# A change to a kernel

A Trainium2 kernel in raw Bass. Each change is traced through the code before it is run; then its result is given, and at the end why.

## The inputs

From the reference program:

~~~python
kernel_name = 'mk_decoder_preln_d1_seqx_r2_4d5424'
~~~

The reference program's inputs, by name, type and shape:

~~~text
x: float32 [4, 1024, 512]
ctx_1024: float32 [4, 64, 512]
L0_attn_W_qkv: float32 [512, 3072]
L0_attn_W_out: float32 [1024, 512]
L0_xattn_Wq: float32 [512, 512]
L0_xattn_Wk: float32 [512, 512]
L0_xattn_Wv: float32 [512, 512]
L0_xattn_Wo: float32 [512, 512]
L0_xattn_bo: float32 [512]
L0_xattn_Wbeta: float32 [16, 512]
L0_xattn_bbeta: float32 [16]
L0_xattn_Walpha: float32 [16, 512]
L0_xattn_balpha: float32 [16]
L0_xattn_gq: float32 [32]
L0_xattn_bq: float32 [32]
L0_xattn_gk: float32 [32]
L0_xattn_bk: float32 [32]
L0_ffn_router_w: float32 [512, 8]
L0_ffn_router_b: float32 [8]
L0_ffn_we_gate: float32 [8, 512, 512]
L0_ffn_we_up: float32 [8, 512, 512]
L0_ffn_we_down: float32 [8, 512, 512]
~~~

## The kernel

This version passes the check below. Parts that the changes do not touch are left out, as marked.

~~~python
from contextlib import ExitStack
import concourse.bass as bass
from concourse import mybir
import numpy as np
F32 = mybir.dt.float32
F32R = mybir.dt.float32r
BF16 = mybir.dt.bfloat16
I32 = mybir.dt.int32
U32 = mybir.dt.uint32
ALU = mybir.AluOpType
ACT = mybir.ActivationFunctionType
AXX = mybir.AxisListType.X
P = 128
B, T, D = 4, 1024, 512
TOK = B * T
NT = TOK // P
ET = D // P
H, HD = 16, 64
SCALE = HD ** -0.5
assert SCALE == 0.125
GH = 4
G = H // GH
QT = T // P
GW = 3 * GH * HD
WCOLS = ET * GW
XH, XD = 16, 32
TC = 64
CT = B * TC // P
NE = 8
BLK = 256
REG = TOK + BLK
NBLK = (2 * TOK) // BLK + NE - 1
NTAB = NBLK + 3
EPS = 1e-5
EPS_NORM = 1e-12
HW = D + 4
C_TOK, C_TOP, C_GAP = D, D + 1, D + 2
CREDIT = 2
MASKED = -1e30
def program(nc, io):
    dram = {}
    def scratch(name, shape, dt):
        dram[name] = nc.dram_tensor("scr_" + name, shape, dt).ap()
        return dram[name]
# ... lines 45 to 51 stand in the diff
    scratch("hs", (NE * REG + BLK, HW), F32)
    with ExitStack() as keep:
        scan = {
            "k2": keep.enter_context(nc.sbuf_tensor("scan_k", [P, TC, XD], F32)),
# ... lines 56 to 63 stand in the diff
            "tab": keep.enter_context(nc.sbuf_tensor("tab", [P, 4, NTAB], I32)),
        }
        memory_phase(nc, io, dram, route)
        expert_phase(nc, io, dram, route)
class Room:
# ... lines 69 to 77 left out
    def sb(self, name, shape, dt=F32):
        return self.ctx.enter_context(self.nc.sbuf_tensor(self.name + name, shape, dt))
    def ps(self, name, shape, dt=F32):
        return self.ctx.enter_context(self.nc.psum_tensor(self.name + name, shape, dt))
    def sem(self, name):
        self.sems.append(self.nc.alloc_semaphore(self.name + name))
        return self.sems[-1]
def wait_alone(eng, sem, value, counter):
    eng.wait_ge(sem, value)
    eng.sem_inc(counter, 1)
class Chain:
    def __init__(self, eng, sem, base=0, counter=None):
        self.eng, self.sem, self.base, self.n, self.counter = eng, sem, base, 0, counter
    def do(self, ins):
        ins.then_inc(self.sem, 1)
        self.n += 1
        return self.n
    def sync(self):
        if self.counter is None:
            self.eng.wait_ge(self.sem, self.base + self.n)
        else:
            wait_alone(self.eng, self.sem, self.base + self.n, self.counter)
# ... lines 100 to 110 stand in the diff
        rstd = rm.sb("rstd", [P, 2])
        eps = rm.sb("eps", [P, 1])
# ... lines 113 to 119 stand in the diff
        bk = rm.sb("bk", [P, XD])
        ident = rm.sb("ident", [P, P])
        kx = rm.sb("kx", [P, D])
        sq = rm.sb("sq", [P, D])
        kn = rm.sb("kn", [P, CT, D])
        vn = rm.sb("vn", [P, CT, D])
# ... lines 126 to 131 stand in the diff
        pG = rm.ps("pG", [P, 512])
        pX = [rm.ps(f"pX{i}", [P, 512]) for i in range(2)]
# ... lines 134 to 148 stand in the diff
        s_tr = rm.sem("tr")
        s_trc = rm.sem("trc")
        s_mm = rm.sem("mm")
        s_v = rm.sem("v")
        s_sq = rm.sem("sq")
        s_dve = rm.sem("dve")
        s_kn = rm.sem("kn")
# ... lines 156 to 251 stand in the diff
                for r in range(2):
                    act.wait_ge(s_rt, 2 * c + r + 1)
                    act.activation(st[:, 2 + 2 * r, :], st[:, 1 + 2 * r, :], ACT.Sqrt).then_inc(s_rs, 1)
# ... lines 255 to 274 stand in the diff
                    mm = pe.transpose(pT[c][:, e * P:(e + 1) * P], ctx[:, c, e * P:(e + 1) * P], ident[:, :])
                mm.then_inc(s_tr, 1)
            for c in range(CT):
                pe.wait_ge(s_trc, c + 1)
                if c:
# ... lines 280 to 320 stand in the diff
            def per_head(x):
                return x.unsqueeze(2).broadcast_to([P, XH, XD])
            def per_dim(x):
                return x[:, :].unsqueeze(1).broadcast_to([P, XH, XD])
            for c in range(CT):
# ... lines 326 to 342 left out
                dve.tensor_reduce(st[:, 3, :], heads(sq[:, :]), AXX, ALU.add).then_inc(s_rt, 1)
# ... lines 344 to 346 left out
                dve.tensor_tensor(heads(kn[:, c, :]), heads(kx[:, :]), per_head(st[:, 5, :]),
                                  ALU.mult).then_inc(s_kn, 1)
                dve.wait_ge(s_kn, c + 1)
            for c in range(CT):
# ... lines 351 to 368 stand in the diff
        kl = rm.sb("kl", [P, 2, T], F32R)
        v2 = rm.sb("v2", [P, 2, QT, GH, 2, HD], F32R)
        pb = [rm.sb(f"pb{i}", [P, T // (1 + i)]) for i in range(2)]
# ... lines 372 to 377 left out
        ident = rm.sb("ident", [P, P])
        identb = rm.sb("identb", [P, P], BF16)
        maskb = rm.sb("maskb", [P, P], BF16)
        M = rm.sb("M", [P, XD // 2, XD])
        sp1 = rm.sb("sp1", [P, XD // 2, XD])
        coef = rm.sb("coef", [P, XD // 2])
        S = [rm.ps(f"S{i}", [P, T // (1 + i)]) for i in range(2)]
        PT = [rm.ps(f"PT{i}", [P, 512]) for i in range(2)]
        O = rm.ps("O", [P, 512])
# ... lines 387 to 393 left out
        s_high = rm.sem("high")
        s_wlow = rm.sem("wlow")
        s_xlow = rm.sem("xlow")
        s_zfull = rm.sem("zfull")
        s_zfree = rm.sem("zfree")
        s_rm = rm.sem("rm")
        s_radd = rm.sem("radd")
        s_rhi = rm.sem("rhi")
        s_rot = rm.sem("rot")
# ... lines 403 to 410 left out
        s_pv = rm.sem("pv")
        s_otmp = rm.sem("otmp")
# ... lines 413 to 418 stand in the diff
        NPAIR = U // 2
        ORDER = (7, 0, 6, 1, 5, 2, 4, 3)
        PAIRS = (3, 0, 2, 1)
        TURN = (5, 6, 9, 10)
# ... lines 423 to 456 left out
                    [(i, 1) for i, j in ends(q_steps(u - 3), 4) if j == 3])
        def sums_turn(u):
# ... lines 459 to 464 stand in the diff
            if b is not None:
                zorder.append(("s", b, 0))
# ... lines 467 to 469 left out
        def zbank(z):
            return Z[zi[z] % 2]
        def splits(u):
            n, w = u // GU, u % GU
            out = []
            if n + 1 < NG:
                if w == 2:
                    out.append(("wv", n + 1))
                if w == 7:
                    out.append(("wq", 2 * n + 2))
                if n % G == G - 1 and 8 <= w < 8 + ET:
                    out.append(("x", n // G + 1, w - 8))
# ... lines 482 to 488 stand in the diff
        wcount, xcount = {}, {}
        for p in pieces:
            if p[0] == "x":
                xcount[p] = len(xcount) + 1
# ... lines 493 to 501 left out
        def x_rows(z):
            return (z[1] // (G * GH // 2)) if z[0] == "q" else z[1] // G
        block = rm.ctx.enter_context(nc.Block())
        @block.sync
        def _(sp):
# ... lines 507 to 509 left out
            def stack(hg):
# ... lines 511 to 514 left out
                for r in range(4):
                    sp.dma_start(qs[r * 32:r * 32 + 32, sl, :].bitcast(F32),
                                 rot[sl * 32:sl * 32 + 32, r, :].bitcast(F32)).then_inc(s_stack[sl], 16)
                    for dup in range(2):
                        p0 = dup * 64 + (r % 2) * 32
# ... lines 520 to 522 left out
            def store(k):
# ... lines 524 to 526 left out
                sp.wait_ge(s_ofree, k + 1)
# ... lines 528 to 530 left out
            def store_sums(b):
                sp.wait_ge(s_zfree, zi[("s", b, 0)] + 1)
# ... lines 533 to 540 stand in the diff
                if u % (2 * QT) in (0, QT + 2) and 0 < u < U - QT:
# ... lines 542 to 550 stand in the diff
            gp.wait_ge(s_pool, 1)
            gp.memset(scl[64:P, :], 1.0).then_inc(s_pool, 1)
# ... lines 553 to 555 left out
            def load(k):
                p = pieces[k]
                if k >= 2:
                    q = pieces[k - 2]
                    if q[0] == "x":
                        gp.wait_ge(s_xlow, xcount[q])
# ... lines 562 to 567 stand in the diff
                else:
                    src = io["wv"][p[1] % G]
                gp.dma_start(raw[:, k % 2, :], src).then_inc(s_load[k % 2], 16)
            def low(p):
                k = pidx[p]
                if p[0] != "x":
                    hi, lo = target(p)
                    gp.wait_ge(s_high, k + 1)
                    gp.tensor_tensor(lo, raw[:, k % 2, :], hi.bitcast(F32), ALU.subtract).then_inc(s_wlow, 1)
                if k + 2 < len(pieces):
                    load(k + 2)
            load(0)
            load(1)
            gp.wait_ge(s_pool, 4)
            gp.affine_select(out=identb[:, :], in_=identb[:, :], compare_op=ALU.not_equal, fill=1.0,
# ... lines 583 to 611 stand in the diff
                w = XD // 2
                while w:
                    ch.step(gp.tensor_tensor(sp1[:, :, 0:w], sp1[:, :, 0:w], sp1[:, :, w:2 * w], ALU.add))
# ... lines 615 to 623 left out
            for u in range(U):
                for i, j in ends(q_steps(u - 1), 4):
                    if j % 2:
                        rope_add(i, j // 2)
                for i, c in rope_turn(u):
# ... lines 629 to 634 stand in the diff
                gp.dma_start(dram["mem"][:, :, a * half:(a + 1) * half, :].rearrange("b h i j -> (b h) (i j)"),
                             M[a * 64:(a + 1) * 64, :, :].rearrange("p i j -> p (i j)")).then_inc(s_mem, 16)
            gp.wait_ge(s_mem, 32)
        @block.tensor
        def _(pe):
# ... lines 640 to 643 left out
                pe.matmul(out, lhs(0), rhs(1), start=False, stop=False)
                return pe.matmul(out, lhs(1), rhs(0), start=False, stop=stop)
# ... lines 646 to 654 stand in the diff
                if e == 0:
                    z_ready(("q", i, j))
                mm = split_mm(zbank(("q", i, j))[:, :], lambda k: wq[:, k, e, a * P:(a + 1) * P],
                              lambda k: xT[:, k, e, c * 512:(c + 1) * 512], e == 0, e == ET - 1)
                if e == ET - 1:
                    mm.then_inc(s_zfull, 1)
            def project_v(n, k):
# ... lines 662 to 665 left out
                mm = split_mm(zbank(("v", n, j))[:, tt * 256:(tt + 1) * 256],
# ... lines 667 to 697 left out
            def values(k):
# ... lines 699 to 703 left out
                if k % (GU // 2) == 0:
                    pe.wait_ge(s_zfree, zi[("v", n, 3)] + 1)
                nk = 2 * PAIRS[j] + 2
                for part, ready in ((0, s_pthi), (1, s_ptlo)):
                    pe.wait_ge(ready, done)
                    for kt in range(nk):
                        c0 = P if kt == nk - 1 else 0
                        mm = pe.matmul(O[:, c0:2 * P], v2[:, n % 2, kt, h, :, :].rearrange("p a d -> p (a d)"),
# ... lines 712 to 717 stand in the diff
                q, v = q_steps(u), v_steps(u)
                if q:
                    half = (q[1] + q[2] + 1) // 2
                    for k in range(half, q[2]) if late else range(q[1], half):
                        project(q[0], k)
                if v:
                    half = (v[1] + v[2] + 1) // 2
# ... lines 725 to 733 left out
            for u in range(U + 6):
# ... lines 735 to 737 left out
                if b is not None:
# ... lines 739 to 744 stand in the diff
                fill(u, 1)
                if values_turn(u) is not None:
                    values(values_turn(u))
        @block.scalar
        def _(act):
            act.wait_ge(s_pool, 2)
            act.wait_ge(s_const, 48)
            act.activation(cos[:, :], cos[:, :], ACT.Copy, scale=scl[:, 0:1]).then_inc(s_tab, 1)
            act.activation(sin[:, :], sin[:, :], ACT.Copy, scale=scl[:, 0:1]).then_inc(s_tab, 1)
            def high(p):
                k = pidx[p]
                hi, lo = target(p)
                act.wait_ge(s_load[k % 2], 16 * (k // 2 + 1))
                if p[0] == "x" and p[1]:
                    act.wait_ge(s_zfull, zi[("q", p[1] * G * GH // 2 - 1, 3)] + 1)
                if p[0] == "wq" and p[1]:
                    act.wait_ge(s_zfull, zi[("q", p[1] - 1, 3)] + 1)
                if p[0] == "wv" and p[1]:
                    act.wait_ge(s_zfull, zi[("v", p[1] - 1, 3)] + 1)
                act.activation(hi, raw[:, k % 2, :], ACT.Copy).then_inc(s_high, 1)
            def rope_high(i, c):
                act.wait_ge(s_radd, 4 * i + 2 * c + 2)
                if i:
# ... lines 768 to 774 stand in the diff
                if n >= 2 and j == 0:
                    act.wait_ge(s_pv, (n - 1) * GU // 2)
                act.activation(v2[:, n % 2, 2 * j:2 * j + 2, :, 0, :],
                               zbank(("v", n, j))[:, :].rearrange("p (t h d) -> p t h d", t=2, h=GH),
                               ACT.Copy).then_inc(s_vhi, 1)
            def exps(u):
# ... lines 781 to 783 left out
                cols = (tile_of(u) + 1) * P
                b, col = u // (GU * G), u % (GU * G) // QT * QT + tile_of(u)
                act.activation(pb[u % 2][:, 0:cols], S[u % 2][:, 0:cols], ACT.Exp,
                               bias=nmax[:, u % GU:u % GU + 1], scale=1.0,
                               accum_out=rsum[:, b % 2, col:col + 1]).then_inc(s_exp, 1)
            def part_high(u):
# ... lines 790 to 792 left out
                for s in range(uses[u % QT]):
                    m = min(4, qt + 1 - 4 * s)
                    act.wait_ge(s_ptfull, k + s + 1)
                    act.activation(pt[u % 2][:, 0, 4 * s:4 * s + m, (qt % 2) * P:(qt % 2 + 1) * P],
                                   PT[(k + s) % 2][:, 0:m * P].rearrange("p (k q) -> p k q", k=m),
                                   ACT.Copy).then_inc(s_pthi, 1)
# ... lines 799 to 809 stand in the diff
                if values_turn(u - 1) is not None:
# ... lines 811 to 822 left out
        def _(dve):
            dve.wait_ge(s_tab, 2)
            def x_low(p):
                k = pidx[p]
                hi, lo = target(p)
                dve.wait_ge(s_high, k + 1)
                dve.tensor_tensor(lo, raw[:, k % 2, :], hi.bitcast(F32), ALU.subtract).then_inc(s_xlow, 1)
            def rope_mult(i, j):
                c, a = j // 2, j % 2
                z = ("q", i, j)
                first, second = (cos, sin) if a == 0 else (sin, cos)
                cols = slice(c * 512, (c + 1) * 512)
# ... lines 835 to 842 stand in the diff
                                  zbank(("v", n, j))[:, :].rearrange("p (t h d) -> p t h d", t=2, h=GH),
                                  v2[:, n % 2, 2 * j:2 * j + 2, :, 0, :].bitcast(F32),
                                  ALU.subtract).then_inc(s_zfree, 1)
            def rowmax(u):
                cols = (tile_of(u) + 1) * P
# ... lines 848 to 850 left out
            def part_low(u):
                qt, k = tile_of(u), pt_index(u)
                q = slice((qt % 2) * P, (qt % 2 + 1) * P)
                for s in range(uses[u % QT]):
                    m = min(4, qt + 1 - 4 * s)
                    dve.wait_ge(s_pthi, k + s + 1)
                    dve.tensor_tensor(pt[u % 2][:, 1, 4 * s:4 * s + m, q],
                                      PT[(k + s) % 2][:, 0:m * P].rearrange("p (k q) -> p k q", k=m),
                                      pt[u % 2][:, 0, 4 * s:4 * s + m, q].bitcast(F32),
                                      ALU.subtract).then_inc(s_ptlo, 1)
            def sums(b):
                dve.wait_ge(s_zfull, zi[("s", b, 0)] + 1)
                if b:
                    dve.wait_ge(s_rst, 16 * G * b)
                dve.reciprocal(rT[:, :], zbank(("s", b, 0))[:, 0:P]).then_inc(s_zfree, 1)
            def out_add(k):
                dve.wait_ge(s_otmp, k + 1)
# ... lines 868 to 875 stand in the diff
                v_low(0, j)
            for u in range(U + 6):
                if u < U:
# ... lines 879 to 884 stand in the diff
                    sums(sums_turn(u))
# ... lines 886 to 921 left out
        ident = rm.sb("ident", [P, P])
        zero = rm.sb("zero", [P, BLK // P, HW])
        eps = rm.sb("eps", [P, 1])
# ... lines 925 to 934 left out
        mv = rm.sb("mv", [P, 2, 2])
        sd = rm.sb("sd", [P, 2])
        rs = rm.sb("rs", [P, 2])
# ... lines 938 to 957 left out
        pT = [rm.ps(f"T{i}", [P, 512]) for i in range(2)]
# ... lines 959 to 1036 left out
            def load(r, j):
                t = r * QT + j
                wait_alone(sp, s["ahi"], t - 1 + CR, s["any"])
                wait_alone(sp, s["alo"], t - 1 + CR, s["any"])
                wait_alone(sp, s["x2"], t - 1 + CR, s["any"])
                a = dram["attT"][bass.ds(t, 1), :, :].rearrange("o p (f t) -> p (o f) t", t=P)
                sp.dma_start(att[:, j % 2, :, :], a).then_inc(s[f"attl{j % 2}"], 16)
                d = dram["rinv"].rearrange("h b q p -> h (b q) p")[:, bass.ds(t, 1), :]
                d = d.rearrange("(f a) o p -> a (o f) p", a=2)
                for a in range(2):
                    sp.dma_start(rb[a * 64:(a + 1) * 64, j % 2, :, :],
                                 d[a].partition_broadcast(64)).then_inc(s[f"attl{j % 2}"], 16)
                sp.dma_start(x[:, j % 2, :], io["x"][bass.ds(t * P, P), :]).then_inc(s[f"xl{j % 2}"], 16)
            def step(r, i):
                if i == LAG and here(r, QT):
                    wait_alone(sp, s["mwp"], 4 * (r + 1) + CR, s["any"])
                    load_memory(r + 1)
                if here(r, i + 2):
                    load(r, i + 2)
                if here(r, i - 2):
                    t = r * QT + i - 2
                    wait_alone(sp, s["x3"], t + 1 + CR, s["any"])
                    sp.dma_start(io["out"][bass.ds(t * P, P), :], x3[:, i % 2, :]).then_inc(s[f"st3{i % 2}"], 16)
# ... lines 1060 to 1100 left out
            def step(r, i):
                t = r * QT + i
                if here(r, i):
                    gp.wait_ge(s["x2"], t + 1 + CR)
                    if after(r, i, 4):
                        gp.wait_ge(s["x3"], t - 3 + CR)
                    gp.tensor_tensor(x2b[:, i % 4, :], x2[:, i % 2, :], bo[:, :], ALU.add).then_inc(s["x2b"], 1)
                if here(r, i - 1):
                    j = i - 1
                    gp.wait_ge(s["hrs"], t)
                    if after(r, j, 2):
                        gp.wait_ge(s["T"], turned("q", r, j - 2))
                    gp.tensor_tensor(qn[:, j % 2, :].rearrange("p (h j) -> p h j", h=XH),
                                     qc[:, j % 2, :].rearrange("p (h j) -> p h j", h=XH),
                                     hs3[:, j % 2, :].unsqueeze(2).broadcast_to([P, XH, XD]),
                                     ALU.mult).then_inc(s["qn"], 1)
                if here(r, i + 2):
                    att_scale(r, i + 2)
                if here(r, i - 4):
                    j = i - 4
                    wait_alone(gp, s["pos"], t - 4 + 1 + CR, s["any"])
                    for k in range(2):
                        gp.indirect_dma_start(dram["hs"][:, :],
                                              bass.IndirectOffsetOnAxis(ap=pi[:, j % QT, k:k + 1], axis=0),
                                              hn[:, j % QT, :], None).then_inc(s[f"sc{j % 4}"], 16)
                    if after(r, j, 2):
                        gp.wait_ge(s[f"sc{(j - 2) % 4}"], 32 * (r * QT // 4 + (j - 2) // 4 + 1))
                        gp.sem_inc(s["scd"], 1)
# ... lines 1129 to 1136 left out
            pe.sem_inc(s["T"], CR)
# ... lines 1138 to 1437 left out
def expert_phase(nc, io, dram, route):
    with Room(nc, "e_") as rm:
        WM = ET * D
        RT = BLK // P
        raw = rm.sb("raw", [P, 3, WM])
        w = rm.sb("w", [P, 3, 2, WM], F32R)
        rows = rm.sb("rows", [P, RT, HW])
# ... lines 1445 to 1455 left out
        ident = rm.sb("ident", [P, P])
        part = rm.sb("part", [P, 1], I32)
        partf = rm.sb("partf", [P, 1])
        same = rm.sb("same", [P, NTAB])
        first = rm.sb("first", [P, NTAB])
        source = rm.sb("source", [P, 3, NTAB], I32)
        ix = rm.sb("ix", [P, 3], I32)
        pT, pG, pU, pY = ([rm.ps(f"{n}{i}", [P, 512]) for i in range(2)] for n in "TGUY")
# ... lines 1464 to 1487 left out
            gp.tensor_copy(partf[:, :], part[:, :]).then_inc(s["part"], 1)
# ... lines 1489 to 1702 left out
    wqk = [rows(np.concatenate([two(q, i), two(k, i)], axis=2).reshape(D, 2 * P)) for i in range(H // 2)]
# ... lines 1704 to 1707 left out
    rot = np.tile(angles.T, (GH, 1))
# ... lines 1709 to 1724 left out
    io = {n[3:]: nc.dram_tensor(n, x.shape, mybir.dt.from_np(x.dtype), kind="ExternalInput").ap()
          for n, x in arrays.items()}
# ... lines 1727 to 1730 left out
~~~

## The check

Each version is built for the chip and then run in the instruction-level simulator with its race detector on. The run must end, and the outputs must be finite and agree with the reference within bounds. A version can fail by a data race, a semaphore race, a deadlock, NaN or inf, wrong values, a read of memory that it has not written, or a refusal by the build. The simulator fills memory that was never written with NaN and refuses most reads of bytes that still belong to an earlier tile.

## Change 1, to the kernel above

~~~diff
--- before.py
+++ after.py
@@ -45,7 +45,7 @@
     scratch("xnT", (B, D, T), F32)
     scratch("kc", (B * TC, D), F32)
     scratch("vc", (B * TC, D), F32)
-    scratch("ba", (B * TC, 2 * XH), F32)
+    scratch("ba", (2 * XH, B * TC), F32)
     scratch("mem", (B, XH, XD, XD), F32)
     scratch("attT", (NT, P, 8 * P), F32)
     scratch("rinv", (H, B, QT, P), F32)
@@ -56,8 +56,13 @@
             "v2": keep.enter_context(nc.sbuf_tensor("scan_v", [P, TC, XD // 2], F32)),
             "ab": keep.enter_context(nc.sbuf_tensor("scan_ab", [P, 2, TC], F32)),
         }
-        context_phase(nc, io, dram, scan)
-        attention_phase(nc, io, dram, scan)
+        early = {
+            "xT": keep.enter_context(nc.sbuf_tensor("early_xT", [P, 2, ET, T], F32R)),
+            "wq": keep.enter_context(nc.sbuf_tensor("early_wq", [P, 2, ET, 2 * P], F32R)),
+            "wv": keep.enter_context(nc.sbuf_tensor("early_wv", [P, 2, ET, GH * HD], F32R)),
+        }
+        context_phase(nc, io, dram, scan, early)
+        attention_phase(nc, io, dram, scan, early)
     with ExitStack() as keep:
         route = {
             "expert": keep.enter_context(nc.sbuf_tensor("expert", [P, NTAB], F32)),
@@ -100,11 +105,12 @@
     def step(self, ins):
         self.do(ins)
         self.sync()
-def context_phase(nc, io, dram, scan):
+def context_phase(nc, io, dram, scan, early):
     with Room(nc, "c_") as rm:
-        xt = rm.sb("xt", [P, 2, 4, D])
+        xT, wq, wv = early["xT"], early["wq"], early["wv"]
+        xt = rm.sb("xt", [P, QT, D])
         xn = rm.sb("xn", [P, 2, D])
-        xs = rm.sb("xs", [P, 2, ET, T // 2])
+        raw = rm.sb("raw", [P, 2, T])
         bst = rm.sb("bst", [P, 6])
         mv = rm.sb("mv", [P, 2, 2])
         sd = rm.sb("sd", [P, 2])
@@ -113,7 +119,7 @@
         ctx = rm.sb("ctx", [P, CT, D])
         ctxT = rm.sb("ctxT", [P, ET, CT * P])
         wk = rm.sb("wk", [P, ET, D])
-        wv = rm.sb("wv", [P, ET, D])
+        wvc = rm.sb("wvc", [P, ET, D])
         wg = rm.sb("wg", [P, ET, 2 * XH])
         gb = rm.sb("gb", [P, 2 * XH])
         gk = rm.sb("gk", [P, XD])
@@ -126,6 +132,7 @@
         st = rm.sb("st", [P, 6, XH])
         gt = rm.sb("gt", [P, CT, 2 * XH])
         gt2 = rm.sb("gt2", [P, CT, 2 * XH])
+        gT = rm.sb("gT", [2 * XH, CT * P])
         pT = [rm.ps(f"pT{i}", [P, 512]) for i in range(2)]
         pK = rm.ps("pK", [P, 512])
         pV = rm.ps("pV", [P, 512])
@@ -134,15 +141,17 @@
         s_any = rm.sem("any")
         s_eps = rm.sem("eps")
         s_x = [rm.sem(f"x{i}") for i in range(2)]
+        s_raw = [rm.sem(f"raw{i}") for i in range(2)]
+        s_whi = rm.sem("whi")
+        s_wlo = rm.sem("wlo")
         s_bn = rm.sem("bn")
         s_mv = rm.sem("mv")
         s_sd = rm.sem("sd")
         s_rstd = rm.sem("rstd")
         s_xn = rm.sem("xn")
         s_xt = rm.sem("xt")
-        s_xs = rm.sem("xs")
-        s_xst = [rm.sem(f"xst{i}") for i in range(2)]
-        s_xfree = rm.sem("xfree")
+        s_xhi = rm.sem("xhi")
+        s_xlo = rm.sem("xlo")
         s_id = rm.sem("id")
         s_in = rm.sem("in")
         s_pk = rm.sem("pk")
@@ -156,96 +165,68 @@
         s_g1 = rm.sem("g1")
         s_g2 = rm.sem("g2")
         s_g3 = rm.sem("g3")
+        s_gT = rm.sem("gT")
+        s_gc = rm.sem("gc")
         s_rt = rm.sem("rt")
         s_rs = rm.sem("rs")
         s_out = rm.sem("out")
-        s_scan = rm.sem("scan")
         n_in = 16 * 7
         block = rm.ctx.enter_context(nc.Block())
         @block.sync
         def _(sp):
             sp.dma_start(ident[:, :], io["ident"]).then_inc(s_id, 16)
+            for half in range(2):
+                rows = io["x"][half * T // 2:(half + 1) * T // 2, :]
+                sp.dma_start(xt[:, half * 4:half * 4 + 4, :], rows.rearrange("(j p) d -> p j d", p=P)
+                             ).then_inc(s_x[half], 16)
             sp.dma_start(ctx[:, :, :], io["ctx"].rearrange("(t p) d -> p t d", p=P)).then_inc(s_in, 16)
-            for dst, src in ((wk, "wkT"), (wv, "wvT"), (wg, "wgT")):
+            for dst, src in ((wk, "wkT"), (wvc, "wvT"), (wg, "wgT")):
                 sp.dma_start(dst[:, :, :], io[src].rearrange("(e p) n -> p e n", p=P)).then_inc(s_in, 16)
             sp.dma_start(gb[:, :], io["gbias"].partition_broadcast(P)).then_inc(s_in, 16)
             sp.dma_start(gk[:, :], io["gk"].partition_broadcast(P)).then_inc(s_in, 16)
             sp.dma_start(bk[:, :], io["bk"].partition_broadcast(P)).then_inc(s_in, 16)
-            sp.wait_ge(s_kn, CT)
-            sp.wait_ge(s_v, CT)
-            sp.wait_ge(s_g3, CT)
             for c in range(CT):
                 rows = slice(c * P, (c + 1) * P)
+                sp.wait_ge(s_v, c + 1)
+                sp.dma_start(dram["vc"][rows, :], vn[:, c, :]).then_inc(s_out, 16)
+                sp.wait_ge(s_kn, c + 1)
                 sp.dma_start(dram["kc"][rows, :], kn[:, c, :]).then_inc(s_out, 16)
-                sp.dma_start(dram["vc"][rows, :], vn[:, c, :]).then_inc(s_out, 16)
-                sp.dma_start(dram["ba"][rows, :], gt[:, c, :]).then_inc(s_out, 16)
-            sp.wait_ge(s_out, 16 * 3 * CT)
-            n = 0
-            for half in range(2):
-                for b in range(B):
-                    p0 = half * B * XH + b * XH
-                    dst = slice(p0, p0 + XH)
-                    rows = slice(b * TC, (b + 1) * TC)
-                    sp.dma_start(scan["k2"][dst, :, :],
-                                 dram["kc"][rows, :].rearrange("t (h j) -> h t j", h=XH)).then_inc(s_scan, 16)
-                    v = dram["vc"][rows, :].rearrange("t (h a i) -> h a t i", h=XH, a=2)
-                    sp.dma_start(scan["v2"][dst, :, :], v[:, half]).then_inc(s_scan, 16)
-                    for a in range(2):
-                        sp.dma_start(scan["ab"][dst, a, :],
-                                     dram["ba"][rows, a * XH:(a + 1) * XH].rearrange("t h -> h t"),
-                                     allow_slow_non_contiguous=True).then_inc(s_scan, 16)
-                    n += 4
-            sp.wait_ge(s_scan, 16 * n)
+            sp.wait_ge(s_gc, CT)
+            sp.dma_start(dram["ba"][:, :], gT[:, :]).then_inc(s_out, 16)
+            sp.wait_ge(s_out, 16 * (2 * CT + 1))
         @block.gpsimd
         def _(gp):
             gp.memset(eps[:, :], EPS).then_inc(s_eps, 1)
-            def load(b, half):
-                rows = io["x"][bass.ds(b * T + half * T // 2, T // 2), :]
-                gp.dma_start(xt[:, half, :, :], rows.rearrange("(j p) d -> p j d", p=P)).then_inc(s_x[half], 16)
-            def batch(b, more):
-                for half in range(2):
-                    wait_alone(gp, s_xs, b * QT + 4 * half + 4 + CREDIT, s_any)
-                    dst = dram["xnT"][bass.ds(b, 1), :, half * T // 2:(half + 1) * T // 2]
-                    gp.dma_start(dst.rearrange("o (e p) t -> p (o e) t", p=P), xs[:, half, :, :]
-                                 ).then_inc(s_xst[half], 16)
-                    if more:
-                        load(b + 1, half)
-                if more:
-                    for half in range(2):
-                        gp.wait_ge(s_xst[half], 16 * (b + 1))
-                        gp.sem_inc(s_xfree, 1)
-            for half in range(2):
-                load(0, half)
-            with gp.Fori(0, B - 1) as b:
-                batch(b, True)
-            batch(B - 1, False)
-            for half in range(2):
-                gp.wait_ge(s_xst[half], 16 * B)
+            gp.dma_start(raw[:, 0, :], io["wqk"][0]).then_inc(s_raw[0], 16)
+            gp.dma_start(raw[:, 1, :], io["wv"][0]).then_inc(s_raw[1], 16)
+            for i, w in enumerate((wq, wv)):
+                gp.wait_ge(s_whi, i + 1)
+                gp.tensor_tensor(w[:, 1, :, :].rearrange("p e n -> p (e n)"), raw[:, i, :],
+                                 w[:, 0, :, :].rearrange("p e n -> p (e n)").bitcast(F32),
+                                 ALU.subtract).then_inc(s_wlo, 1)
         @block.scalar
         def _(act):
-            def norm_batch(b):
-                def ln_scale(t):
-                    act.wait_ge(s_mv, b * QT + t + 1)
-                    act.activation(sd[:, t % 2:t % 2 + 1], mv[:, t % 2, 1:2], ACT.Sqrt, bias=eps[:, 0:1],
-                                   scale=1.0).then_inc(s_sd, 1)
-                ln_scale(0)
-                for t in range(QT):
-                    if t + 1 < QT:
-                        ln_scale(t + 1)
-                    if t % 4 == 0:
-                        act.wait_ge(s_xfree, 2 * b + t // 4 - 1 + CREDIT)
-                    act.wait_ge(s_xt, b * QT + t + 1)
-                    act.activation(xs[:, t // 4, :, (t % 4) * P:(t % 4 + 1) * P],
-                                   pX[t % 2][:, :].rearrange("p (e t) -> p e t", e=ET), ACT.Copy).then_inc(s_xs, 1)
-            act.sem_inc(s_xs, CREDIT)
-            act.sem_inc(s_xfree, CREDIT)
+            def ln_scale(t):
+                act.wait_ge(s_mv, t + 1)
+                act.activation(sd[:, t % 2:t % 2 + 1], mv[:, t % 2, 1:2], ACT.Sqrt, bias=eps[:, 0:1],
+                               scale=1.0).then_inc(s_sd, 1)
             act.wait_ge(s_eps, 1)
-            norm_batch(0)
+            ln_scale(0)
+            for t in range(QT):
+                if t + 1 < QT:
+                    ln_scale(t + 1)
+                act.wait_ge(s_xt, t + 1)
+                act.activation(xT[:, 0, :, t * P:(t + 1) * P],
+                               pX[t % 2][:, :].rearrange("p (e t) -> p e t", e=ET), ACT.Copy).then_inc(s_xhi, 1)
             act.wait_ge(s_in, n_in)
             for c in range(CT):
                 act.wait_ge(s_tr, c + 1)
                 act.activation(ctxT[:, :, c * P:(c + 1) * P], pT[c][:, :].rearrange("p (e t) -> p e t", e=ET),
                                ACT.Copy).then_inc(s_trc, 1)
+            for i, w in enumerate((wq, wv)):
+                act.wait_ge(s_raw[i], 16)
+                act.activation(w[:, 0, :, :].rearrange("p e n -> p (e n)"), raw[:, i, :],
+                               ACT.Copy).then_inc(s_whi, 1)
             for c in range(CT):
                 act.wait_ge(s_mm, 3 * c + 2)
                 act.activation(vn[:, c, :], pV[:, :], ACT.Copy).then_inc(s_v, 1)
@@ -255,20 +236,20 @@
             for c in range(CT):
                 act.wait_ge(s_g1, c + 1)
                 act.activation(gt2[:, c, :], gt[:, c, :], ACT.Exp, scale=-1.0).then_inc(s_g2, 1)
-            with act.Fori(1, B) as b:
-                norm_batch(b)
+            for c in range(CT):
+                act.wait_ge(s_gT, c + 1)
+                act.activation(gT[:, c * P:(c + 1) * P], pT[c][0:2 * XH, 0:P], ACT.Copy).then_inc(s_gc, 1)
         @block.tensor
         def _(pe):
-            def norm_batch(b):
-                for t in range(QT):
-                    pe.wait_ge(s_xn, b * QT + t + 1)
-                    pe.wait_ge(s_xs, b * QT + t - 2 + 1 + CREDIT)
-                    for e in range(ET):
-                        mm = pe.transpose(pX[t % 2][:, e * P:(e + 1) * P], xn[:, t % 2, e * P:(e + 1) * P],
-                                          ident[:, :])
-                    mm.then_inc(s_xt, 1)
             pe.wait_ge(s_id, 16)
-            norm_batch(0)
+            for t in range(QT):
+                pe.wait_ge(s_xn, t + 1)
+                if t >= 2:
+                    pe.wait_ge(s_xlo, t - 1)
+                for e in range(ET):
+                    mm = pe.transpose(pX[t % 2][:, e * P:(e + 1) * P], xn[:, t % 2, e * P:(e + 1) * P],
+                                      ident[:, :])
+                mm.then_inc(s_xt, 1)
             pe.wait_ge(s_in, n_in)
             for c in range(CT):
                 for e in range(ET):
@@ -280,41 +261,46 @@
                     pe.wait_ge(s_pk, c)
                     pe.wait_ge(s_g1, c)
                     pe.wait_ge(s_v, c)
-                for out, w, n in ((pK, wk, D), (pV, wv, D), (pG, wg, 2 * XH)):
+                for out, w, n in ((pK, wk, D), (pV, wvc, D), (pG, wg, 2 * XH)):
                     for e in range(ET):
                         mm = pe.matmul(out[:, 0:n], ctxT[:, e, c * P:(c + 1) * P], w[:, e, :],
                                        start=e == 0, stop=e == ET - 1)
                     mm.then_inc(s_mm, 1)
-            with pe.Fori(1, B) as b:
-                norm_batch(b)
+            for c in range(CT):
+                pe.wait_ge(s_g3, c + 1)
+                pe.wait_ge(s_trc, c + 1)
+                pe.transpose(pT[c][0:2 * XH, 0:P], gt[:, c, :], ident[:, :]).then_inc(s_gT, 1)
         @block.vector
         def _(dve):
             ch = Chain(dve, s_dve)
-            def norm_batch(b):
-                def stats(t):
-                    i = b * QT + t
-                    if t % 4 == 0:
-                        dve.wait_ge(s_x[t // 4], 16 * (b + 1))
-                    dve.bn_stats(bst[:, :], xt[:, t // 4, t % 4, :]).then_inc(s_bn, 1)
-                    wait_alone(dve, s_bn, i + 1, s_any)
-                    dve.bn_aggr(mv[:, t % 2, :], bst[:, :]).then_inc(s_mv, 1)
-                    dve.wait_ge(s_mv, i + 1)
-                def normalise(t):
-                    i = b * QT + t
-                    dve.wait_ge(s_sd, i + 1)
-                    dve.reciprocal(rstd[:, t % 2:t % 2 + 1], sd[:, t % 2:t % 2 + 1]).then_inc(s_rstd, 1)
-                    dve.wait_ge(s_rstd, i + 1)
-                    if t >= 2:
-                        dve.wait_ge(s_xt, i - 1)
-                    dve.tensor_scalar(xn[:, t % 2, :], xt[:, t // 4, t % 4, :], mv[:, t % 2, 0:1],
-                                      rstd[:, t % 2:t % 2 + 1], ALU.subtract, ALU.mult).then_inc(s_xn, 1)
-                stats(0)
-                for t in range(QT):
-                    if t + 1 < QT:
-                        stats(t + 1)
-                    normalise(t)
-                dve.wait_ge(s_xt, (b + 1) * QT)
-            norm_batch(0)
+            def stats(t):
+                dve.wait_ge(s_x[t // 4], 16)
+                dve.bn_stats(bst[:, :], xt[:, t, :]).then_inc(s_bn, 1)
+                dve.wait_ge(s_bn, t + 1)
+                dve.bn_aggr(mv[:, t % 2, :], bst[:, :]).then_inc(s_mv, 1)
+                dve.wait_ge(s_mv, t + 1)
+            def normalise(t):
+                dve.wait_ge(s_sd, t + 1)
+                dve.reciprocal(rstd[:, t % 2:t % 2 + 1], sd[:, t % 2:t % 2 + 1]).then_inc(s_rstd, 1)
+                dve.wait_ge(s_rstd, t + 1)
+                if t >= 2:
+                    dve.wait_ge(s_xt, t - 1)
+                dve.tensor_scalar(xn[:, t % 2, :], xt[:, t, :], mv[:, t % 2, 0:1],
+                                  rstd[:, t % 2:t % 2 + 1], ALU.subtract, ALU.mult).then_inc(s_xn, 1)
+            def low(t):
+                dve.wait_ge(s_xhi, t + 1)
+                cols = slice(t * P, (t + 1) * P)
+                dve.tensor_tensor(xT[:, 1, :, cols], pX[t % 2][:, :].rearrange("p (e t) -> p e t", e=ET),
+                                  xT[:, 0, :, cols].bitcast(F32), ALU.subtract).then_inc(s_xlo, 1)
+            stats(0)
+            for t in range(QT):
+                if t + 1 < QT:
+                    stats(t + 1)
+                normalise(t)
+                if t:
+                    low(t - 1)
+            low(QT - 1)
+            dve.wait_ge(s_xn, QT)
             dve.wait_ge(s_in, n_in)
             def heads(x):
                 return x.rearrange("p (h j) -> p h j", h=XH)
@@ -351,18 +337,20 @@
                 dve.wait_ge(s_g2, c + 1)
                 ch.step(dve.tensor_scalar(gt2[:, c, :], gt2[:, c, :], 1.0, None, ALU.add))
                 dve.reciprocal(gt[:, c, :], gt2[:, c, :]).then_inc(s_g3, 1)
-            with dve.Fori(1, B) as b:
-                norm_batch(b)
-def attention_phase(nc, io, dram, scan):
+def attention_phase(nc, io, dram, scan, early):
     with Room(nc, "a_") as rm:
-        wq = rm.sb("wq", [P, 2, ET, 2 * P], F32R)
-        wv = rm.sb("wv", [P, 2, ET, GH * HD], F32R)
-        xT = rm.sb("xT", [P, 2, ET, T], F32R)
+        wq, wv, xT = early["wq"], early["wv"], early["xT"]
         raw = rm.sb("raw", [P, 2, T])
         cos = rm.sb("cos", [P, T])
         sin = rm.sb("sin", [P, T])
         scl = rm.sb("scl", [P, 1])
-        tmp = rm.sb("tmp", [P, 2, 4, 512])
+        tmp = rm.sb("tmp", [P, 2, 2, 512])
+        part = rm.sb("part", [P, 2, 512])
+        xt = rm.sb("xt", [P, D])
+        xs = rm.sb("xs", [P, D])
+        bst = rm.sb("bst", [P, 6])
+        mv = rm.sb("mv", [P, 2])
+        nw = rm.sb("nw", [P, 5])
         rot = rm.sb("rot", [P, 4, T], F32R)
         qs = rm.sb("qs", [P, 2, T], F32R)
         kh = rm.sb("kh", [P, 2, T], F32R)
@@ -413,6 +401,15 @@
         s_ofree = rm.sem("ofree")
         s_ost = [rm.sem(f"ost{i}") for i in range(4)]
         s_rst = rm.sem("rst")
+        s_scan = rm.sem("scan")
+        s_x = rm.sem("x")
+        s_bn = rm.sem("bn")
+        s_mv = rm.sem("mv")
+        s_rstd = rm.sem("rstd")
+        s_xn = rm.sem("xn")
+        s_xt = rm.sem("xt")
+        s_xs = rm.sem("xs")
+        s_xst = rm.sem("xst")
         NG = B * G
         U = NG * GH * QT
         GU = GH * QT
@@ -459,6 +456,12 @@
             if u >= GU * G and u % (GU * G) == 4:
                 return u // (GU * G) - 1
             return None
+        TILES = (3, 14, 25, 36, 47, 58, 69, 80)
+        def tile_in(u, lag):
+            b, w = (u - lag) // (GU * G), (u - lag) % (GU * G)
+            if u >= lag and w in TILES and b + 1 < B:
+                return b * QT + TILES.index(w)
+            return None
         zorder = [("q", 0, j) for j in range(4)] + [("v", 0, j) for j in range(4)]
         for u in range(-4, U + 6):
             b = sums_turn(u)
@@ -482,7 +485,7 @@
                 if w == 23:
                     out.append(("wq", 2 * n + 3))
             return out
-        pieces = [("x", 0, e) for e in range(ET)] + [("wq", 0), ("wv", 0), ("wq", 1)]
+        pieces = [("wq", 1)]
         for u in range(U):
             pieces += splits(u)
         pidx = {p: k for k, p in enumerate(pieces)}
@@ -533,8 +536,25 @@
                 for g in range(G):
                     sp.dma_start(dram["rinv"][g * GH:(g + 1) * GH, b:b + 1, :, :].rearrange("h o q p -> h (o q) p"),
                                  rT[g * GH * QT:(g + 1) * GH * QT, :]).then_inc(s_rst, 16)
+            def store_tile(m):
+                b, t = m // QT + 1, m % QT
+                sp.wait_ge(s_xs, 2 * m + 2)
+                sp.dma_start(dram["xnT"][b:b + 1, :, t * P:(t + 1) * P].rearrange("o (e p) t -> p (o e) t", p=P),
+                             xs[:, :].rearrange("p (e t) -> p e t", e=ET)).then_inc(s_xst, 16)
             stack(0)
             stack(1)
+            for half in range(2):
+                for b in range(B):
+                    p0 = half * B * XH + b * XH
+                    dst = slice(p0, p0 + XH)
+                    rows = slice(b * TC, (b + 1) * TC)
+                    sp.dma_start(scan["k2"][dst, :, :],
+                                 dram["kc"][rows, :].rearrange("t (h j) -> h t j", h=XH)).then_inc(s_scan, 16)
+                    v = dram["vc"][rows, :].rearrange("t (h a i) -> h a t i", h=XH, a=2)
+                    sp.dma_start(scan["v2"][dst, :, :], v[:, half]).then_inc(s_scan, 16)
+                    for a in range(2):
+                        sp.dma_start(scan["ab"][dst, a, :], dram["ba"][a * XH:(a + 1) * XH, rows]
+                                     ).then_inc(s_scan, 16)
             for u in range(U + 6):
                 if values_turn(u - 1) is not None:
                     store(values_turn(u - 1))
@@ -542,9 +562,12 @@
                     stack(u // QT + 1)
                 if sums_turn(u - 1) is not None:
                     store_sums(sums_turn(u - 1))
+                if tile_in(u, 9) is not None:
+                    store_tile(tile_in(u, 9))
             sp.wait_ge(s_rst, 16 * G * B)
             for i in range(4):
                 sp.wait_ge(s_ost[i], 16 * NPAIR // 4)
+            sp.wait_ge(s_xst, 16 * QT * (B - 1))
         @block.gpsimd
         def _(gp):
             gp.memset(scl[0:64, :], SCALE).then_inc(s_pool, 1)
@@ -562,6 +585,7 @@
                     else:
                         gp.wait_ge(s_wlow, wcount[q])
                 if p[0] == "x":
+                    gp.wait_ge(s_xst, 16 * QT * p[1])
                     src = dram["xnT"][p[1], p[2] * P:(p[2] + 1) * P, :]
                 elif p[0] == "wq":
                     src = io["wqk"][pair_of(p[1])]
@@ -583,29 +607,44 @@
                              base=0, pattern=[[-1, P]], channel_multiplier=1).then_inc(s_pool, 1)
             gp.affine_select(out=maskb[:, :], in_=maskb[:, :], compare_op=ALU.is_ge, fill=MASKED,
                              base=0, pattern=[[-1, P]], channel_multiplier=1).then_inc(s_pool, 1)
-            for p in pieces[0:6]:
-                low(p)
             def rope_add(i, c):
                 gp.wait_ge(s_zfree, zi[("q", i, 2 * c + 1)] + 1)
-                gp.tensor_tensor(tmp[:, c, 0, :], tmp[:, c, 0, :], tmp[:, c, 1, :],
-                                 ALU.subtract).then_inc(s_radd, 1)
-                gp.tensor_tensor(tmp[:, c, 2, :], tmp[:, c, 2, :], tmp[:, c, 3, :], ALU.add).then_inc(s_radd, 1)
+                gp.tensor_tensor(tmp[:, c, 0, :], tmp[:, c, 0, :], part[:, 0, :], ALU.subtract).then_inc(s_radd, 1)
+                gp.tensor_tensor(tmp[:, c, 1, :], tmp[:, c, 1, :], part[:, 1, :], ALU.add).then_inc(s_radd, 1)
             def rope_low(i, c):
                 cols = slice(c * 512, (c + 1) * 512)
                 for r in range(2):
                     gp.wait_ge(s_rhi, 4 * i + 2 * c + r + 1)
-                    gp.tensor_tensor(rot[:, 2 + r, cols], tmp[:, c, 2 * r, :], rot[:, r, cols].bitcast(F32),
+                    gp.tensor_tensor(rot[:, 2 + r, cols], tmp[:, c, r, :], rot[:, r, cols].bitcast(F32),
                                      ALU.subtract).then_inc(s_rot, 1)
+            def fetch_tile(m):
+                if m:
+                    gp.wait_ge(s_xt, 2 * m)
+                gp.dma_start(xt[:, :], io["x"][T + m * P:T + (m + 1) * P, :]).then_inc(s_x, 16)
+            rs = Chain(gp, s_rstd)
+            rs.step(gp.memset(nw[:, 4:5], -0.5))
+            def norm_tile(m):
+                gp.wait_ge(s_mv, m + 1)
+                rs.step(gp.tensor_scalar(nw[:, 0:1], mv[:, 1:2], EPS, None, ALU.add))
+                rs.step(gp.tensor_tensor(nw[:, 1:2], nw[:, 0:1], nw[:, 4:5], ALU.pow))
+                rs.step(gp.tensor_tensor(nw[:, 2:3], nw[:, 1:2], nw[:, 1:2], ALU.mult))
+                rs.step(gp.tensor_tensor(nw[:, 2:3], nw[:, 2:3], nw[:, 0:1], ALU.mult))
+                rs.step(gp.tensor_scalar(nw[:, 2:3], nw[:, 2:3], -0.5, 1.5, ALU.mult, ALU.add))
+                rs.step(gp.tensor_tensor(nw[:, 3:4], nw[:, 1:2], nw[:, 2:3], ALU.mult))
+                gp.tensor_scalar(xt[:, :], xt[:, :], mv[:, 0:1], nw[:, 3:4], ALU.subtract,
+                                 ALU.mult).then_inc(s_xn, 1)
             for c in range(2):
                 rope_add(0, c)
                 rope_low(0, c)
-            low(pieces[6])
+            low(pieces[0])
             ch = Chain(gp, s_sc)
             half = XD // 2
             bv = scan["v2"]
-            ch.do(gp.memset(M[:, :, :], 0.0))
-            ch.step(gp.tensor_tensor(bv[:, :, :], bv[:, :, :],
-                                     scan["ab"][:, 0, :].unsqueeze(2).broadcast_to([P, TC, half]), ALU.mult))
+            def context_start():
+                gp.wait_ge(s_scan, 16 * 32)
+                ch.do(gp.memset(M[:, :, :], 0.0))
+                ch.step(gp.tensor_tensor(bv[:, :, :], bv[:, :, :],
+                                         scan["ab"][:, 0, :].unsqueeze(2).broadcast_to([P, TC, half]), ALU.mult))
             def context_row(t):
                 kt = scan["k2"][:, t:t + 1, :].broadcast_to([P, half, XD])
                 ch.step(gp.tensor_tensor(sp1[:, :, :], M[:, :, :], kt, ALU.mult))
@@ -629,6 +668,12 @@
                     rope_low(i, c)
                 for p in splits(u):
                     low(p)
+                if tile_in(u, 0) is not None:
+                    fetch_tile(tile_in(u, 0))
+                if tile_in(u, 3) is not None:
+                    norm_tile(tile_in(u, 3))
+                if u == 9:
+                    context_start()
                 if u % (2 * QT) in (11, 14):
                     context_row(2 * (u // (2 * QT)) + u % (2 * QT) // 14)
             for a in range(2):
@@ -646,9 +691,12 @@
             def z_ready(z):
                 if zi[z] >= 2:
                     pe.wait_ge(s_zfree, zi[z] - 1)
-                if z[0] != "s":
-                    pe.wait_ge(s_xlow, xcount[("x", x_rows(z), ET - 1)])
-                    pe.wait_ge(s_wlow, wcount[("wq" if z[0] == "q" else "wv", z[1])])
+                if z[0] in ("q", "v"):
+                    x, w = ("x", x_rows(z), ET - 1), ("wq" if z[0] == "q" else "wv", z[1])
+                    if x in xcount:
+                        pe.wait_ge(s_xlow, xcount[x])
+                    if w in wcount:
+                        pe.wait_ge(s_wlow, wcount[w])
             def project(i, k):
                 j, e = k // 4, k % 4
                 c, a = j // 2, j % 2
@@ -712,6 +760,14 @@
                                        pt[j % 2][:, part, kt, c0:2 * P],
                                        start=kt == 0 and part == 0, stop=kt == nk - 1 and part == 1)
                 mm.then_inc(s_pv, 1)
+            def turn_tile(m, a):
+                if m + a:
+                    pe.wait_ge(s_xs, 2 * m + a)
+                pe.wait_ge(s_xn, m + 1)
+                for k in range(2):
+                    mm = pe.transpose(O[:, (2 + k) * P:(3 + k) * P],
+                                      xt[:, (2 * a + k) * P:(2 * a + k + 1) * P], ident[:, :])
+                mm.then_inc(s_xt, 1)
             def fill(u, late):
                 if u >= U:
                     return
@@ -739,6 +795,9 @@
                     z_ready(("s", b, 0))
                     pe.wait_ge(s_exp, GU * G * (b + 1))
                     pe.transpose(zbank(("s", b, 0))[:, 0:P], rsum[:, b % 2, :], ident[:, :]).then_inc(s_zfull, 1)
+                for a in range(2):
+                    if tile_in(u, 5 + 2 * a) is not None:
+                        turn_tile(tile_in(u, 5 + 2 * a), a)
                 fill(u, 0)
                 if 2 <= u < U + 2:
                     turn(u - 2)
@@ -768,7 +827,7 @@
                     for sl in range(2):
                         act.wait_ge(s_stack[sl], 192 * i)
                 for r in range(2):
-                    act.activation(rot[:, r, c * 512:(c + 1) * 512], tmp[:, c, 2 * r, :],
+                    act.activation(rot[:, r, c * 512:(c + 1) * 512], tmp[:, c, r, :],
                                    ACT.Copy).then_inc(s_rhi, 1)
             def v_high(n, j):
                 act.wait_ge(s_zfull, zi[("v", n, j)] + 1)
@@ -799,11 +858,9 @@
             def out_low(k):
                 act.wait_ge(s_pv, k + 1)
                 act.activation(otmp[:, :], O[HD:P, 0:2 * P], ACT.Copy).then_inc(s_otmp, 1)
-            for p in pieces[0:6]:
-                high(p)
             for c in range(2):
                 rope_high(0, c)
-            high(pieces[6])
+            high(pieces[0])
             for j in range(4):
                 v_high(0, j)
             for u in range(U + 6):
@@ -835,8 +892,23 @@
                 dve.wait_ge(s_zfull, zi[z] + 1)
                 if i:
                     dve.wait_ge(s_rot, 4 * i - 2 + 2 * c)
-                dve.tensor_tensor(tmp[:, c, a, :], zbank(z)[:, :], first[:, cols], ALU.mult).then_inc(s_rm, 1)
-                dve.tensor_tensor(tmp[:, c, 2 + a, :], zbank(z)[:, :], second[:, cols], ALU.mult).then_inc(s_zfree, 1)
+                if a and i + c:
+                    dve.wait_ge(s_radd, 4 * i + 2 * c)
+                out = (tmp[:, c, 0, :], tmp[:, c, 1, :]) if a == 0 else (part[:, 0, :], part[:, 1, :])
+                dve.tensor_tensor(out[0], zbank(z)[:, :], first[:, cols], ALU.mult).then_inc(s_rm, 1)
+                dve.tensor_tensor(out[1], zbank(z)[:, :], second[:, cols], ALU.mult).then_inc(s_zfree, 1)
+            def tile_stats(m):
+                dve.wait_ge(s_x, 16 * (m + 1))
+                dve.bn_stats(bst[:, :], xt[:, :]).then_inc(s_bn, 1)
+                dve.wait_ge(s_bn, m + 1)
+                if m:
+                    dve.wait_ge(s_xn, m)
+                dve.bn_aggr(mv[:, :], bst[:, :]).then_inc(s_mv, 1)
+            def tile_out(m, a):
+                dve.wait_ge(s_xt, 2 * m + a + 1)
+                if m:
+                    dve.wait_ge(s_xst, 16 * m)
+                dve.tensor_copy(xs[:, a * 2 * P:(a + 1) * 2 * P], O[:, 2 * P:4 * P]).then_inc(s_xs, 1)
             def v_low(n, j):
                 dve.wait_ge(s_vhi, 4 * n + j + 1)
                 dve.tensor_tensor(v2[:, n % 2, 2 * j:2 * j + 2, :, 1, :],
@@ -868,8 +940,6 @@
                 if k >= 4:
                     dve.wait_ge(s_ost[k % 4], 16 * (k // 4))
                 dve.tensor_tensor(ot[:, k % 4, :], O[0:HD, 0:2 * P], otmp[:, :], ALU.add).then_inc(s_ofree, 1)
-            for e in range(ET):
-                x_low(("x", 0, e))
             for j in range(4):
                 rope_mult(0, j)
             for j in range(4):
@@ -879,6 +949,11 @@
                     rowmax(u)
                 if values_turn(u - 1) is not None:
                     out_add(values_turn(u - 1))
+                if tile_in(u, 2) is not None:
+                    tile_stats(tile_in(u, 2))
+                for a in range(2):
+                    if tile_in(u, 6 + 2 * a) is not None:
+                        tile_out(tile_in(u, 6 + 2 * a), a)
                 for i, j in ends(q_steps(u - 1), 4):
                     rope_mult(i, j)
                 if sums_turn(u) is not None:
~~~

### Trace

1. Hunks in order.
- `ba` scratch becomes (32, 256).
- `early` holds `xT`, `wq`, `wv` across both phases.
- Context phase: `xt` [P, 8, D], `raw`, `wvc`, `gT`; semaphores `s_raw`, `s_whi`, `s_wlo`, `s_xhi`, `s_xlo`, `s_gT`, `s_gc`.
- SP loads batch 0 and stores `vc`, `kc`, `ba`. Pool loads `raw` and forms the weight lows. ACT writes the highs and `gT`. PE transposes into `pX` and `pT[c][0:32]`. DVE gains `low`.
- Attention phase: smaller `tmp`, new `part`, `xt`, `xs`, `bst`, `mv`, `nw`, nine semaphores, `tile_in`; `pieces` starts at `("wq", 1)`.
- SP takes the scan loads and `store_tile`. Pool gains `fetch_tile`, `norm_tile` (with `ALU.pow`), `context_start`. `z_ready` becomes conditional. PE gains `turn_tile` into `O[:, 256:512]`. DVE gains `tile_stats`, `tile_out`.

2. Context, x path. `pX[t % 2]` is written by PE, read by ACT after `s_xt >= t + 1`, then read by DVE after `s_xhi >= t + 1`, so the two readers never overlap. PE reuses the bank after `s_xlo >= t - 1`; at t=2 that is `low(0)`. Can this stall? DVE runs `normalise(2)` after `low(0)` and needs `s_xt >= 1`, which is met. ACT's `ln_scale(t + 1)` needs `stats(t + 1)`, which DVE issues before `normalise(t)`. `mv` slot 0 is rewritten by `stats(2)` after `normalise(0)` waited for `s_sd >= 1`, so ACT's read is over. DVE's own read of that slot in `normalise(0)` is a write after read on one FIFO queue, with `bn_stats` and its `s_bn` wait in between. No cycle forms.

3. Context, weights and gates. ACT waits `s_raw[i] >= 16` before the high; Pool waits `s_whi >= i + 1` before the low. `raw[:, i, :]` holds 1024 elements, matching ET·256. `s_wlo` has no waiter in this phase; `Room`'s exit is in lines left out. The gate transpose waits `s_g3 >= c + 1` and `s_trc >= c + 1`, the latter covering ACT's earlier read of `pT[c]`. The store waits `s_gc >= 2`, and `s_out` totals 16·5 = 80. The scan read `ba[a*16:(a+1)*16, rows]` is [16, 64] and fits `scan["ab"][dst, a, :]`. The scan DMAs number 2·4·4 = 32, equal to `s_scan >= 16 * 32`. `context_start` at u=9 precedes the first `context_row` at u=11.

4. `pieces`. `load(0)` is `wq 1` and `load(1)` is `wv 1`. `high(("wq", 1))` keeps its wait on `("q", 0, 3)`. `z_ready` skips `("x", 0, ET - 1)`, `("wq", 0)` and `("wv", 0)`, which the context phase filled. The first x piece falls at n=3, w=8, so u=104, with `s_xst >= 128`. It is loaded two pieces earlier, around u=87 to 98. Tile 7 is stored at u=89 on SP after its norm at u=83 on Pool, which precedes that load. With `wv 4` at u=98 and `wq 8` at u=103, `load` of the first x piece is issued by `low` at u=98, past 89.

5. `part`. DVE writes it for `a == 1` after `s_radd >= 4i + 2c`. For (0,1) that is 2, both adds of (0,0); for (1,0) it is 4. `rope_add` waits for `s_zfree` of `("q", i, 2c + 1)`, the second product, which the FIFO places behind the first. The `s_rot` wait for `tmp` is unchanged; at (1,0) it is 2, both `rope_low(0, 0)` reads.

6. Tile chain, m=0 (w=3): fetch at u=3, stats 5, norm 6, turns 8 and 10, outs 9 and 11, store 12; the next fetch comes at 14 after `s_xt >= 2`. The in-place write of `xt` follows `s_mv`, which follows `bn_stats`. `bn_aggr` waits `s_xn >= m`; `bst` is rewritten after `s_x`, which descends from `s_xt`, `s_xn`, `s_mv`. Is `nw` safe against the previous tile's final read? `s_mv >= m + 1` follows `s_xn >= m`, so it is. `xs` waits `s_xst >= 16m`. One DMA per semaphore is in flight. For m=23: `s_xs >= 48`, final `s_xst` = 384 = 16·8·3.

7. Bank `O`. It is [P, 512] fp32, one 2 KiB bank. Columns 0:256 are written by `values`, read by ACT in `out_low` (partitions 64 to 127) and by DVE in `out_add` (0 to 63). New accesses: PE transposes into columns 256:512 and a DVE copy out of them, both on all 128 partitions. The Trainium skill, PSUM — Partial Sum Buffer, states that two engines on the same bank and quadrant collide even at disjoint columns, reads against reads included.

8. Does a wait keep `turn_tile` from the readers of columns 0:256? Its waits are `s_xs` and `s_xn` only; neither `s_otmp` nor `s_ofree` appears. `TURN = (5, 6, 9, 10)` suggests `values` at u%8 in {5, 6, 1, 2}; `values_turn` itself is left out. The lags look chosen around that: with TILES mod 8 = 3, 6, 1, 4, 7, 2, 5, 0, turns fall at w+5 and w+7, covering every residue. So whatever the residues, some turn lands one step after a `values`. Tile 0, a=1, is at u=10. PE issues it after `values` of u=9, where one exists. ACT's `out_low` then starts on `s_pv`, while PE proceeds to the transposes, having waited for `tile_out(0, 0)` but not for `out_low`. PE write and ACT read share quadrants 2 and 3 with nothing between them.

9. Does a wait keep `tile_out` from the next `values`? Take turn at u, out at u+1. On PE, `values` at the end of step u writes columns 0:256; its printed waits are `s_zfree`, `s_pthi`, `s_ptlo`, and further waits sit in lines left out, which this change leaves untouched and which cannot name the new `s_xs`. DVE runs `out_add` of that `values` at u+1 before `tile_out`, so that pair is ordered, and `out_low` with it. The `values` of step u+1 is different: it is released by `out_add`, which stands ahead of `tile_out` on DVE. Only a later DVE increment, such as `s_ptlo` or `s_zfree`, could order it. If the DVE increments that PE waits for came from earlier work, the matmuls can overlap the copy. This second collision is possible; that of step 8 does not depend on it.

10. Accumulation bits. The transposes sit between `values` groups in PE order, and each group opens with `start` at kt=0, part=0 over columns 0:256. No open group is cleared, and values survive.

11. Legality and space. On whether `ALU.pow` is allowed in a Pool `tensor_tensor`, the Trainium skill does not say. Pool operands are all SBUF. `low` has one PSUM input. Attention space: `tmp` drops 8 KiB, `part`, `xt`, `xs` add 8 KiB, small tiles add under 200 bytes; the total cannot be formed. Context adds 48 KiB for `early`, and `raw` replaces the larger `xs`.

12. Weighing. Counts and SBUF hand-offs close. The unordered pair in step 8, PE transposes into bank `O` against ACT's `out_low` or DVE's `out_add`, has no closing line and arises on at least some tiles, since the turns cover all residues. A build refusal over `pow` or space would come earlier but rests on nothing printed. The likely first failure is a PSUM bank conflict, provided the detector tracks banks and not bytes.

Verdict before the run: it fails with a data race (chance of passing: 38 in 100).

### Result

The version failed with a data race.

~~~text
PsumBankConflict: PSUM bank conflict (core 0): PE WRITE(a_O) and the earlier DVE READ(a_O) both use PSUM bank 5, partitions 0-31, and nothing orders them: the earlier instruction is DVE instruction #114 and engine PE is only synchronized with DVE instructions through #111.
Prior Instruction I-22459 : DVE TensorTensor wait:S[a_otmp]>=2 out=[dt.float32@a_ot_set+256:[[1024, 64], [1, 256]]] in=[dt.float32@a_O_set:[[512, 64], [1, 256]], dt.float32@a_otmp_set:[[256, 64], [1, 256]]] op=AluOpType.add  update:S[a_ofree]++1
Current Instruction I-4651 :  PE Matmult wait:S[a_xn]>=1 out=[dt.float32@a_O_set+256:[[512, 128], [1, 128]]] in=[dt.float32@a_ident_set:[[128, 128], [1, 128]], dt.float32@a_xt_set:[[512, 128], [1, 128]]] start_tensor_calc=True stop_tensor_calc=True is_transpose=True tile_size=(128, 128) tile_position=(0, 0) 
~~~

## Trying a fix

Step 8 found this: `turn_tile` has no wait for bank `a_O`'s readers `out_low` and `out_add`. The PE transpose waiting `a_xn` >= 1 meets DVE #114, `out_add(1)`, while PE knows DVE only through #111. `s_ofree` must order it; step 9's reverse pair needs `s_xs` before `values`.

~~~diff
--- before.py
+++ after.py
@@ -798,4 +798,5 @@
                 for a in range(2):
                     if tile_in(u, 5 + 2 * a) is not None:
+                        pe.wait_ge(s_ofree, sum(values_turn(v) is not None for v in range(u)))
                         turn_tile(tile_in(u, 5 + 2 * a), a)
                 fill(u, 0)
@@ -804,4 +805,7 @@
                 fill(u, 1)
                 if values_turn(u) is not None:
+                    turned = sum(tile_in(v, 5 + 2 * a) is not None for v in range(u) for a in range(2))
+                    if turned:
+                        pe.wait_ge(s_xs, turned)
                     values(values_turn(u))
         @block.scalar
~~~

`s_ofree` now covers every earlier `values`, its `out_low` included. `s_xs` covers turns of earlier steps; a turn of the same step must stay out, because `out_add` precedes its `tile_out` on DVE and already orders it. The new risk is a deadlock if a left-out line of ACT or DVE needs later PE work, which seems unlikely. A later fault, such as wrong values through `pow`, may still be hidden. Chance of passing: 75 in 100.

The patched version passed the check.

The run confirms that the patched version is free of the reported conflict; it was not run on a chip. The patch cures the fault and keeps every part of the change. It gives up the overlap of the transposes with `out_low` and `out_add`, and of `values` with an earlier step's `tile_out`. The `s_xs` hunk was never tested alone, so its need is argued, not proven. Both hunks count calls of `values_turn` and `tile_in`, so neither needs the guess at `TURN`; before the run, that they could not deadlock rested on left-out lines.

## Why change 1 failed

The rule stands in the Trainium skill, PSUM — Partial Sum Buffer: two engines on one bank and quadrant collide even at disjoint columns. Before the change, `values` was the only printed writer of `O`, with `out_low` and `out_add` its printed readers; the guard on reuse is likely in the left-out lines of `values`. On a chip an overlap raises `PSUM_COLLISION` and can corrupt the read.

The trace in hindsight. Step 8 decided it: `turn_tile` waits on neither `s_otmp` nor `s_ofree`. It followed `out_low` as the reader; step 12 also listed `out_add`, which the message names.

Step 8's example, a=1 at u=10, is not the reported one. I-4651 reads `a_xt_set` with no offset, where a=1 would start at column 256, so the write is a=0 of tile 0, at u=8. If the guess at `TURN` in step 8 holds, `out_add(1)` likely follows `values` of u=6.

Step 9's second collision is guarded in the patched version, but no run showed it. The doubts of step 11 are settled for this check: `ALU.pow` and the space were accepted. Steps 3, 4 and 9 leaned on left-out lines.

To carry over. When a change puts a new writer or reader into unused columns of a PSUM bank, check that semaphore waits, direct or through a chain of instructions, or a draining all-engine barrier order it against every access of another engine to that bank and quadrant, in both directions; disjoint columns and a lag in loop steps order nothing.
